# A change to a kernel

A Trainium2 kernel in raw Bass. Each change is traced through the code before it is run; then its result is given, and at the end why.

## The inputs

From the reference program:

~~~python
kernel_name = 'mk_xattn_ffn_d2_seqx_r4_5a370c'
~~~

The reference program's inputs, by name, type and shape:

~~~text
x: float32 [32, 128, 256]
ctx_1024: float32 [32, 128, 256]
mask_BxS_bk1: bool [32, 128]
L0_ffn_w12: float32 [8, 1024, 256]
L0_ffn_w3: float32 [8, 256, 512]
L0_ffn_gate_w: float32 [8, 256]
L1_ffn_w1: float32 [1024, 256]
L1_ffn_b1: float32 [1024]
L1_ffn_w2: float32 [256, 1024]
L1_ffn_b2: float32 [256]
~~~

## The kernel

This version passes the check below. Parts that the changes do not touch are left out, as marked.

~~~python
from contextlib import ExitStack
import concourse.bass as bass
from concourse import mybir
ALU = mybir.AluOpType
ACT = mybir.ActivationFunctionType
DT = mybir.dt
F32, F32R, F16, BF16 = DT.float32, DT.float32r, DT.float16, DT.bfloat16
I32, U32, U8 = DT.int32, DT.uint32, DT.uint8
AX_X = mybir.AxisListType.X
P = 128
T = 32
D = 256
DC = D // P
E = 8
H = 512
HC = H // P
F = 1024
FC = F // P
Q = 4
NQ = T // Q
R = 2 * Q
NR = T // R
NB = 2 * T + E - 1
REGION = T * P + P
SPARE = E * REGION
Z_ROWS = SPARE + (E - 1) * P
ZP = 14
# ... lines 28 to 34 stand in the diff
LN_EPS = 1e-5
RMS_EPS = 1e-6
QUANT_EPS = 1e-5
NEG_BIG = 1e9
Z_SCALE = 1024.0
# ... lines 40 to 46 left out
def after(eng, sem, count):
    if not (isinstance(count, int) and count <= 0):
        eng.wait_ge(sem, count)
# ... lines 50 to 55 left out
class Chain:
    def __init__(self, eng, sem, start):
        self.eng, self.sem, self.start, self.n = eng, sem, start, 0
    def post(self, ins):
        ins.then_inc(self.sem, 1)
        self.n += 1
    def join(self):
        self.eng.wait_ge(self.sem, self.start + self.n)
    def link(self, ins):
        self.post(ins)
        self.join()
def advance(sequence, n):
    for _ in range(n):
        next(sequence, None)
# ... lines 70 to 81 left out
        chain.post(dve.scalar_tensor_tensor(out=u, in0=u, scalar=-0.5, in1=v, op0=ALU.mult, op1=ALU.mult))
        yield
        chain.join()
        chain.post(dve.scalar_tensor_tensor(out=y, in0=u, scalar=1.5, in1=y, op0=ALU.add, op1=ALU.mult))
# ... lines 86 to 98 left out
    chain.post(dve.scalar_tensor_tensor(out=var, in0=a, scalar=0.25, in1=var, op0=ALU.mult, op1=ALU.add))
# ... lines 100 to 102 left out
def at_tile(step, i, k, behind):
    shift, kk = divmod(k - behind, R)
# ... lines 105 to 111 stand in the diff
    whole = ExitStack()
    with whole:
        def sbw(name, shape, dt):
            return whole.enter_context(nc.sbuf_tensor(name, shape, dt))
        def sem(name):
            return whole.enter_context(nc.semaphore(name))
        PS = whole.enter_context(nc.psum_tensor("banks", [P, 8, 512], F32))
        X1 = sbw("x_rows", [P, T, D], F32)
        ident = sbw("ident", [P, P], F32)
# ... lines 121 to 124 left out
        def sbm(name, shape, dt):
            return moe.enter_context(nc.sbuf_tensor(name, shape, dt))
        W12 = sbm("w12_parts", [P, E, 2, DC, 2 * H], F16)
        W3H = sbm("w3_high", [P, E, HC, D], F32R)
        W3L = sbm("w3_low", [P, E, HC, D], F32R)
        blk_inv = sbm("blk_inv", [P, NB], F32)
        blk_exp = sbm("blk_exp", [P, NB], I32)
        blk_row = sbm("blk_row", [P, NB], I32)
# ... lines 133 to 139 stand in the diff
        with nc.Block() as block:
            @block.sync
# ... lines 142 to 160 left out
def raw_w12(W12, w12_raw, e):
    if e == E - 1:
        return w12_raw[:, :]
    return W12[:, e + 1, :, :, :].rearrange("p a c h -> p (a c h)").bitcast(F32)
# ... lines 165 to 171 stand in the diff
    dl = sbm("gaps", [P, T], F32)
    told_in = sbm("told_in", [P, NB, 4], F32)
    blk_code = sbm("blk_code", [P, NB], F32)
    spill = sbm("spill_rows", [P, NB], F32)
    hit, aim, share = (sbm(n, [P, READ], F32) for n in ("hits", "aims", "shares"))
# ... lines 177 to 188 stand in the diff
        ones = sb("ones", [P, P])
        tri = sb("tri", [P, P])
        a1 = sb("route_work1", [P, 8, E])
        a2 = sb("route_work2", [P, 8, E])
        a3 = sb("route_work3", [P, 8, E])
        a4 = sb("route_work4", [P, 8, E])
        ones16 = sb("ones16", [P, P], F16)
        lower16 = sb("lower16", [P, P], F16)
        gT = sb("gate_T", [P, DC, E])
# ... lines 198 to 201 left out
        next_row = sb("next_rows", [P, 2, E])
        put_at = sb("places_in_regions", [P, T, 2], U32)
# ... lines 204 to 218 stand in the diff
        c1 = told[:, :, 1]
        sizes = [E * T, NB * (E + 1), NB * (E + 1), NB, NB, E, E, E]
        over, hot, hot2, be, br, n_e, nblk, bend = (
# ... lines 222 to 231 stand in the diff
        g_in, m_in = sem("gate_in"), sem("mask_in")
        ones_made, made, set_up = sem("ones_made"), sem("constants_made"), sem("set_up")
# ... lines 234 to 241 stand in the diff
        exped, told_put = sem("gap_exped"), sem("told_put")
# ... lines 243 to 251 stand in the diff
                   (26, 32, 10, 16), (32, 32, 16, 22), (32, 32, 22, 28), (32, 32, 28, 32))
        batch_step = {1: 1, 2: 4, 3: 6, 4: 12, 5: 18, 6: 24, 7: 30, 8: 34}
        spans, col_x, col_z, batch_x, batch_z = [], {}, {}, {}, {}
        n = 0
        for b, (x0, x1, z0, z1) in enumerate(batches):
# ... lines 257 to 263 left out
        x_stat_step.update({t - 14: (t, t + 1) for t in range(20, T)})
        z_step = {t: t + 7 if t < 4 else t + 9 for t in range(T - 9)}
# ... lines 266 to 281 stand in the diff
            return raw_w12(W12, w12_raw, e)
        def part12(e, part):
            return part_w12(W12, e, part)
        if True:
            def sync0(sp):
                def load_x(g):
# ... lines 288 to 295 stand in the diff
                    sp.dma_start(W3L[:, e, :, :].bitcast(F32), w3[:, e, :, :]).then_inc(w3_in if e else w3_in0, 16)
                sp.dma_start(gT[:, :, :], gate).then_inc(g_in, 16)
                sp.dma_start(mf[:, :], mask).then_inc(m_in, 16)
# ... lines 299 to 303 left out
                for s in range(T):
                    if s % 2 == 0 and s // 2 + 2 < T // 2:
# ... lines 306 to 319 stand in the diff
                _, tail = nc.values_load_multi_w_load_instructions(
                    tail_row[0:1, :], engines=(mybir.EngineType.SP,), min_val=0, max_val=SPARE - P,
                    skip_runtime_bounds_check_because="a region's first row and its count of rows, at most the number of rows")
                for e in range(E):
                    sp.dma_start(z_rows[bass.ds(tail[e], P), :], zeros).then_inc(tails, 16)
# ... lines 325 to 331 stand in the diff
                pool.wait_ge(ones_made, 2)
                pool.affine_select(out=tri[:, :], in_=ones[:, :], compare_op=ALU.is_ge, fill=0.0,
# ... lines 334 to 337 left out
                pool.tensor_copy(ident16[:, :], ident[:, :]).then_inc(made, 1)
                pool.tensor_copy(ones16[:, :], ones[:, :]).then_inc(made, 1)
# ... lines 340 to 346 left out
                iota(exp_base[:, :], [[REGION, E + 1]], 0)
# ... lines 348 to 353 stand in the diff
                pool.iota(spill[:, :], [[P, NB]], base=0, channel_multiplier=1,
                          allow_small_or_imprecise_dtypes=True).then_inc(made, 1)
                def scatter(t):
                    pool.wait_ge(put, PUT * (route_of[t] + 1))
                    pool.wait_ge(zl_made, t + 1)
                    pool.wait_ge(told_put, pieces_done[route_of[t]])
                    for k in range(2):
                        pool.indirect_dma_start(z_rows[:, :], bass.IndirectOffsetOnAxis(ap=put_at[:, t, k:k + 1], axis=0),
                                                zp[:, t % ZP, :], None).then_inc(scattered[t % ZP], 16)
                for t in range(T):
                    scatter(t)
                pool.wait_ge(w_high, PRE)
                pool.wait_ge(w_low, 3 * PRE)
                pool.sem_inc(w_ready, PRE)
                for k in range(ZP):
                    pool.wait_ge(scattered[k], 32 * len(range(k, T, ZP)))
# ... lines 370 to 373 left out
            def act0(act):
# ... lines 375 to 381 left out
                def high_w(e):
# ... lines 383 to 385 left out
                    a.activation(part12(e, 0), raw12(e), ACT.Copy, scale=wsc[:, e:e + 1]).then_inc(w_high, 1)
                    act.wait_ge(w3_in0, 16)
                    after(act, w3_in, 16 * (E - 1) if e else 0)
# ... lines 389 to 402 stand in the diff
                                 bias=nbi[:, c:c + 1]).then_inc(z_made, 1)
                def high_z(t):
# ... lines 405 to 428 stand in the diff
                    high_w(e)
            def pe0(pe):
                def scores(t):
                    after(pe, sm_made, t - 1)
                    pe.wait_ge(c_in[t // 2 % 2], 16 * (t // 4) + 16)
                    bank = PS[:, t % 2, 0:P]
                    for c in range(DC):
# ... lines 436 to 463 stand in the diff
                    pe.wait_ge(picked, PICK * (r + 1))
                    after(pe, put, PUT * r)
                    bank = PS[:, 7, 0:(tn - t0) * E]
                    pe.matmul(bank[:, 0:(t1 - t0) * E], lower16[:, :], both[:, t0:t1, :].rearrange("p t e -> p (t e)"),
                              start=True, stop=False, skip_group_check=True)
                    for t in range(t0, t1):
                        mm = pe.matmul(bank[:, (t + 1 - t0) * E:], ones16[:, :],
                                       both[:, t:t + 1, :].broadcast_to([P, t1 - t, E]),
# ... lines 472 to 493 stand in the diff
                    if t % Q == 0:
                        dve.wait_ge(rows_in[t // Q], 16)
                    v.bn_stats(stt[:, col_x[t], :], x_row(t)).then_inc(x_stat, 1)
                def mask_scores(t):
                    after(dve, qp_made, t - 1)
                    dve.wait_ge(sc_made, t + 1)
                    v.tensor_tensor(sm[:, t % 2, :], PS[:, t % 2, 0:P], tri[:, :], ALU.mult).then_inc(sm_made, 1)
# ... lines 501 to 506 stand in the diff
                def norms(b):
                    lo, hi = spans[b]
                    x0, x1, z0, z1 = batches[b]
                    if x1 > x0:
                        dve.wait_ge(x_stat, x1)
                    if z1:
                        dve.wait_ge(x1_stat, z1)
# ... lines 514 to 561 left out
                def scale():
# ... lines 563 to 575 left out
                def low_z(t):
                    dve.wait_ge(zh_made, t + 1)
                    v.tensor_tensor(zp[:, t % ZP, D // 2:D].bitcast(F16), z[:, t % 2, :], zp[:, t % ZP, 0:D // 2].bitcast(F16), ALU.subtract)\
                        .then_inc(zl_made, 1)
                def low_w(e):
                    dve.wait_ge(w_high, e + 1)
                    after(dve, w_low, 3 * e - 1 if e else 0)
                    for half in range(2):
                        cols = slice(half * 2 * H, (half + 1) * 2 * H)
                        v.scalar_tensor_tensor(out=part12(e, 1)[:, cols], in0=raw12(e)[:, cols], scalar=wsc[:, e:e + 1],
                                               in1=part12(e, 0)[:, cols], op0=ALU.mult, op1=ALU.subtract).then_inc(w_low, 1)
                    dve.wait_ge(w3_high, e + 1)
                    v.tensor_tensor(W3L[:, e, :, :], W3L[:, e, :, :].bitcast(F32), W3H[:, e, :, :].bitcast(F32),
                                    ALU.subtract).then_inc(w_low, 1)
                def choose(r):
                    t0, t1 = ROUTES[r]
                    n = t1 - t0
                    tt = slice(t0, t1)
                    ch = Chain(dve, picked, PICK * r)
                    rev = rev_e[:, :].unsqueeze(1).broadcast_to([P, n, E])
                    def over_e(a):
                        return a[:, tt].unsqueeze(2).broadcast_to([P, n, E])
                    def pick(logits, top, code, one_hot):
                        ch.join()
                        ch.post(v.tensor_reduce(top[:, tt], logits, AX_X, ALU.max))
                        yield
                        ch.join()
                        ch.post(v.tensor_tensor(a1[:, 0:n, :], logits, over_e(top), ALU.is_equal))
                        yield
                        ch.join()
                        ch.post(v.tensor_tensor(a1[:, 0:n, :], a1[:, 0:n, :], rev, ALU.mult))
                        yield
                        ch.join()
                        ch.post(v.tensor_reduce(code[:, tt], a1[:, 0:n, :], AX_X, ALU.max))
                        yield
                        ch.join()
# ... lines 612 to 623 stand in the diff
                    ch.post(v.tensor_tensor(both[:, tt, :], first[:, tt, :], second[:, tt, :], ALU.add))
                    ch.post(v.tensor_tensor(dl[:, tt], m2[:, tt], m1[:, tt], ALU.subtract))
                    assert ch.n == PICK
                def put_down(r):
                    t0, t1 = ROUTES[r]
                    n = t1 - t0
                    tt = slice(t0, t1)
                    ch = Chain(dve, put, PUT * r)
# ... lines 632 to 648 stand in the diff
                    ends = next_row[:, len(ROUTES) % 2, :]
                    dve.wait_ge(put, PUT * len(ROUTES))
# ... lines 651 to 675 left out
                v.memset(unit[:, :], 0.375).then_inc(set_up, 1)
                dve.wait_ge(set_up, 1)
                for b, (x0, x1, z0, z1) in enumerate(batches):
# ... lines 679 to 685 stand in the diff
                for t in range(Q):
# ... lines 687 to 724 stand in the diff
                for e in range(PRE):
                    low_w(e)
    st = ExitStack()
    with st:
        def sb(name, shape, dt=F32):
            return st.enter_context(nc.sbuf_tensor(name, shape, dt))
        win = sb("w12_of_block", [P, 2, 2, DC, 2 * H], F16)
# ... lines 732 to 738 left out
        win_made = sem("moe_w12_of_block")
        gh_made, gl_made, yo_made, ye_made = (sem("moe_" + n) for n in ("hidden_high", "hidden_low", "y", "ye"))
        told_got, weighed = sem("told_got"), sem("rows_weighed")
        moved_out = scattered
        w_ready, w_steps = sem("moe_experts_ready"), sem("moe_w_steps")
        MOVED = [32 * len(range(k, T, ZP)) for k in range(ZP)]
        def moved(j):
            return MOVED[j % ZP] + 16 * (j // ZP) + 16
# ... lines 747 to 751 left out
        if True:
            def sync1(sp):
                def load(j):
                    after(sp, h2_made, j - ZB + 1)
                    sp.dma_start_transpose(zturn[:, j % ZB, :, :], z_rows[bass.ds(rows[j], P), 0:D].bitcast(F16)).then_inc(z_in[j % ZB], 16)
# ... lines 757 to 764 stand in the diff
                    if j % READ == 0:
# ... lines 766 to 768 left out
            def pool1(pool):
# ... lines 770 to 784 left out
                def hand_out(j):
                    pool.wait_ge(weighed, WEIGH * (j // READ + 1))
                    pool.wait_ge(ye_made, j + 1)
                    after(pool, moved_out[j % ZP], moved(j - ZP) if j >= ZP else 0)
                    pool.indirect_dma_start(token_rows[:, :], bass.IndirectOffsetOnAxis(ap=dest[:, j:j + 1], axis=0),
# ... lines 790 to 796 stand in the diff
                    pool.wait_ge(moved_out[j % ZP], moved(j))
                pool.sem_inc(w_ready, 1)
            def pe1(pe):
# ... lines 800 to 805 left out
                def up(j, u):
                    for half, made in ((0, h1_made), (1, h2_made)):
                        for hc in range(HC):
                            at = half * H + hc * P
                            n = 0
                            for c in range(DC):
                                for zp, wp in ((0, 0), (1, 0), (0, 1)):
                                    k = zp * DC + c
                                    mm = pe.matmul(PS[:, 1 + half + 2 * u, hc * P:(hc + 1) * P],
# ... lines 815 to 817 left out
                        mm.then_inc(made, 1)
                def down(j, u, e):
# ... lines 820 to 822 left out
                    for c in range(HC):
                        for gg, w in ((gh, W3L), (gh, W3H), (gl, W3H)):
                            mm = pe.matmul(PS[:, 6 + u, 0:D], gg[:, u, c * P:(c + 1) * P],
# ... lines 826 to 829 left out
                                may_go_up(j + 2)
# ... lines 831 to 837 stand in the diff
                pe.wait_ge(w_low, 3 * PRE)
# ... lines 839 to 849 left out
            def act1(act):
# ... lines 851 to 856 left out
                def round_g(j, u):
                    after(act, yo_made, j - 1)
# ... lines 859 to 870 stand in the diff
                    u = j % 2
# ... lines 872 to 876 left out
            def dve1(dve):
                v = nc.vector
                def hold(j, u):
# ... lines 880 to 883 left out
                    v.tensor_copy(win[:, u, :, :, :].rearrange("p a c h -> p (a c h)"),
                                  W12[:, bass.ds(e[j % READ], 1), :, :, :].rearrange("p b a c h -> p (b a c h)")).then_inc(win_made, 1)
# ... lines 886 to 891 left out
                def rest_g(j, u):
                    after(dve, yo_made, j - 1)
                    dve.wait_ge(gh_made, j + 1)
                    v.tensor_tensor(gl[:, u, :], g[:, :], gh[:, u, :].bitcast(F32), ALU.subtract).then_inc(gl_made, 1)
                def weigh(b):
# ... lines 897 to 907 left out
                    ch.link(v.tensor_tensor(weight[:, cols], hit[:, 0:n], share[:, 0:n], ALU.mult))
                    assert ch.n == WEIGH
                e = []
                dve.wait_ge(tables, TABLES)
                dve.wait_ge(tails, TAILS)
                dve.wait_ge(w_low, 3 * PRE)
                hold(0, 0)
                hold(1, 1)
                hidden(0, 0)
# ... lines 917 to 946 left out
def layer1(nc, sem, PS, X1, ident, ident16, rowmask, token_rows, cd, ctd, b1, b1_rows, b2, w1, w2, od, steps_done, x_in):
    st = ExitStack()
    with st:
        def sb(name, shape, dt=F32):
            return st.enter_context(nc.sbuf_tensor(name, shape, dt))
# ... lines 952 to 966 left out
        ones = sb("ones_ffn", [P, P])
# ... lines 968 to 984 left out
        c_in = [sem(f"c1_in{k}") for k in range(R)]
# ... lines 986 to 989 left out
        x2_own, x2_stat, norms_made, q_made = (sem("a1_" + n) for n in ("x2", "x2_stat", "norms", "q"))
# ... lines 991 to 1002 left out
        t1 = sb("x_rounded", [P, Q, D])
# ... lines 1004 to 1028 left out
        XT, BT, YS = 7, 6, (5, 0)
# ... lines 1030 to 1033 left out
        def x_row(i, k):
            return X1[:, at(i, k), :].rearrange("p a d -> p (a d)")
        if True:
# ... lines 1037 to 1217 left out
            def tensor(pe):
# ... lines 1219 to 1278 left out
                def up(t):
# ... lines 1280 to 1287 left out
                    for half in range(2):
                        mm = pe.matmul(PS[:, 1 + half, :], ialT[:, t // Q % 2, (t % Q) * P:(t % Q + 1) * P],
                                       b3[:, half * 512:(half + 1) * 512], start=False, stop=True)
                    mm.then_inc(h_made, 1)
                def turn_h(t):
# ... lines 1293 to 1297 left out
                    for c in range(FC):
                        mm = pe.transpose(PS[:, 3 + t % 2, :].bitcast(F16)[:, c * P:(c + 1) * P],
                                          low_half(t2[:, t % Q, c * P:(c + 1) * P]), ident16[:, :])
                    mm.then_inc(ht_made, 1)
                def down(t):
# ... lines 1303 to 1306 left out
                    for c in range(FC):
                        mm = pe.matmul(bank, hT[:, t % 2, c * P:(c + 1) * P], w2q[:, c, :], start=False, stop=(c == FC - 1))
                    mm.then_inc(y_made, 1)
# ... lines 1310 to 1325 left out
                        turn_h(s - 5)
            def vector(dve):
# ... lines 1328 to 1334 stand in the diff
                    dve.wait_ge(x2_own, sums_done[t])
                    v.bn_stats(stt[:, t, :], X1[:, t, :]).then_inc(x2_stat, 1)
                def norms(b):
# ... lines 1338 to 1558 left out
                for s in range(T + LATE):
# ... lines 1560 to 1582 left out
                    advance(chain_x, 1)
                    advance(chain_h, 1)
# ... lines 1585 to 1590 stand in the diff
def kernel(x, ctx_1024, mask_BxS_bk1, L0_ffn_w12, L0_ffn_w3, L0_ffn_gate_w, L1_ffn_w1, L1_ffn_b1, L1_ffn_w2, L1_ffn_b2):
    import numpy as np
    import concourse.bacc as bacc
    from concourse.bass_utils import run_bass_kernel_spmd
    nc = bacc.Bacc("TRN2", target_bir_lowering=False, num_devices=1)
    ctx = np.asarray(ctx_1024)
# ... lines 1597 to 1604 stand in the diff
        "gate": by_chunks(np.asarray(L0_ffn_gate_w)),
        "w1": by_chunks(np.asarray(L1_ffn_w1)),
        "b1": np.asarray(L1_ffn_b1),
# ... lines 1608 to 1619 left out
~~~

## The check

Each version is built for the chip and then run in the instruction-level simulator with its race detector on. The run must end, and the outputs must be finite and agree with the reference within bounds. A version can fail by a data race, a semaphore race, a deadlock, NaN or inf, wrong values, a read of memory that it has not written, or a refusal by the build. The simulator fills memory that was never written with NaN and refuses most reads of bytes that still belong to an earlier tile.

## Change 1, to the kernel above

~~~diff
--- before.py
+++ after.py
@@ -28,7 +28,7 @@
 ZW = 2 * D + 8
 PAD = NB * P
 TOKENS = PAD + 2 * T * P
-PRE = 2
+PRE = 3
 WEIGH = 7
 ZB = 4
 READ = 8
@@ -105,7 +105,7 @@
     ii = i + shift
     if not isinstance(ii, int) or 0 <= ii < NR:
         step(ii, kk)
-def build(nc, x, c_rows, c_turned, mask, w12, w3, gate, w1, b1, w2, b2, out):
+def build(nc, x, turned, c_rows, c_turned, mask, w12, w3, gate, w1, b1, w2, b2, out):
     z_rows = nc.dram_tensor("z_rows", (Z_ROWS, ZW // 2), I32, kind="Internal").ap()
     token_rows = nc.dram_tensor("rows_of_tokens", (TOKENS, D), F32, kind="Internal").ap()
     b1_rows = nc.dram_tensor("b1_part_rows", (2, F), F32, kind="Internal").ap()
@@ -133,7 +133,7 @@
         w12_raw = sbm("w12_last_in", [P, DC * 2 * H], F32)
         wsc = sbm("w12_scale", [P, E], F32)
         first_layer = layer0(nc, sem, sbm, PS, X1, ident, ident16, rowmask, W12, W3H, W3L, w12_raw, wsc, blk_exp,
-                             blk_row, blk_inv, z_rows, token_rows, x, c_turned, gate, mask, w12, w3)
+                             blk_row, blk_inv, z_rows, token_rows, x, turned, gate, mask, w12, w3)
         moe.close()
         second_layer = layer1(nc, sem, PS, X1, ident, ident16, rowmask, token_rows, c_rows, c_turned, b1, b1_rows, b2,
                               w1, w2, out, *first_layer[5:])
@@ -165,7 +165,7 @@
 def part_w12(W12, e, part):
     return W12[:, e, part, :, :].rearrange("p c h -> p (c h)")
 def layer0(nc, sem, sbm, PS, X1, ident, ident16, rowmask, W12, W3H, W3L, w12_raw, wsc, blk_exp, blk_row,
-           blk_inv, z_rows, token_rows, xd, ctd, gate, mask, w12, w3):
+           blk_inv, z_rows, token_rows, xd, turned, gate, mask, w12, w3):
     first = sbm("first", [P, T, E], F16)
     second = sbm("second", [P, T, E], F16)
     pos = sbm("places", [P, T, 2], F32)
@@ -177,12 +177,13 @@
     weight = sbm("row_weights", [P, NB], F32)
     dest = sbm("row_tokens", [P, NB], U32)
     shift = sbm("shift", [P, E + 1], F32)
+    nil = sbm("zero_rows", [P, ZW // 2], F32)
     st = ExitStack()
     with st:
         def sb(name, shape, dt=F32):
             return st.enter_context(nc.sbuf_tensor(name, shape, dt))
-        cT = sb("c_T", [P, Q, DC * P])
-        work = sb("work", [P, 7 * D + 2 * E])
+        cT = W12[:, 0, :, :, :].rearrange("p a c h -> p (a c h)").bitcast(F32).rearrange("p (q d) -> p q d", q=Q)
+        work = sb("work", [P, 7 * D + Q * E])
         stt = sb("moments_in", [P, 2 * T, 6])
         msum, mdif, var, rst, tmp, nsc, nbi, unit = (sb(n, [P, 2 * T]) for n in (
             "mean_sums", "mean_gaps", "vars", "rstds", "tmps", "norm_scales", "norm_biases", "units"))
@@ -204,15 +205,18 @@
         tail_row = sb("tail_row", [P, E], I32)
         edge_t = sb("edges", [P, T])
         blk_j = sb("block_id", [P, NB])
-        y, z, zT = (work[:, 2 * D * n:2 * D * (n + 1)].rearrange("p (u d) -> p u d", u=2) for n in range(3))
-        sm = work[:, 6 * D:7 * D].rearrange("p (u s) -> p u s", u=2)
+        y = work[:, 0:Q * (D + E)].rearrange("p (u d) -> p u d", u=Q)
+        z = work[:, Q * (D + E):Q * (D + E) + 2 * D].rearrange("p (u d) -> p u d", u=2)
+        sm = work[:, 6 * D + Q * E:7 * D + Q * E].rearrange("p (u s) -> p u s", u=2)
         zp = sb("z_parts", [P, ZP, ZW // 2], I32)
         ss = sb("square_sums", [P, 2 * E])
         tot = sb("total", [P, E])
         ti = sb("exponent", [P, E], I32)
         tj = sb("exponent_inv", [P, E], I32)
         winv = sb("w12_unscale", [P, E])
-        LG = sb("logits", [P, 8, E])
+        LG = sb("logits", [P, T, E])
+        xg = sb("x_by_gate", [P, T, E])
+        gmean = sb("gate_means", [P, E])
         both = sb("both", [P, T, E], F16)
         m1, m2, c2 = (sb(n, [P, T]) for n in ("max1", "max2", "code2"))
         told = sb("told", [P, T, 4])
@@ -222,10 +226,9 @@
             work[:, sum(sizes[:n]):sum(sizes[:n + 1])] for n in range(len(sizes)))
         over = over.rearrange("p (e t) -> p e t", e=E)
         hot, hot2 = (a.rearrange("p (j e) -> p j e", e=E + 1) for a in (hot, hot2))
-        zeros = cT[:, 0:2, :].rearrange("p a d -> p (a d)").bitcast(I32)[:, 0:ZW // 2]
+        zeros = nil[:, :].bitcast(I32)
         rows_in = [sem(f"x_in{g}") for g in range(NQ)]
-        laid_out = sem("x_laid_out")
-        LAID_OUT = 16 * (NQ + 1)
+        zeroed = sem("second_rows_zeroed")
         c_in = [sem("c_in0"), sem("c_in1")]
         w12_in = [sem(f"w12_in{e}") for e in range(E)]
         w3_in0, w3_in = sem("w3_in0"), sem("w3_in")
@@ -234,8 +237,10 @@
         x_stat, y_made, norms_made = sem("x_stat"), sem("y_made"), sem("norms_made")
         sc_made, sm_made, qp_made, x1_made, x1_stat = (sem(n) for n in (
             "scores_made", "scores_masked", "qproj_made", "x1_made", "x1_stat"))
-        z_made, zh_made, zl_made, zt_made, zt_kept, lg_made = (sem(n) for n in (
-            "z_made", "z_high_made", "z_low_made", "zt_made", "zt_kept", "logits_made"))
+        z_made, zh_made, zl_made, lg_made = (sem(n) for n in (
+            "z_made", "z_high_made", "z_low_made", "logits_made"))
+        g_summed, xg_made, xg_kept, yg_made, gap_made = (sem(n) for n in (
+            "gate_summed", "x_by_gate_made", "x_by_gate_kept", "y_by_gate_made", "gaps_scaled"))
         picked, ranked, put, tables = sem("picked"), sem("ranked"), sem("places_put"), sem("block_tables")
         scattered = [sem(f"z_scattered{k}") for k in range(ZP)]
         zeros_made, tails = sem("zeros_made"), sem("tails_zeroed")
@@ -243,9 +248,9 @@
         squared, totalled, scaled = sem("w12_squared"), sem("w12_totalled"), sem("w12_scaled")
         w_high, w3_high, w_low = sem("w12_high"), sem("w3_high"), sem("w_low")
         SCALE = 9
-        SET_UP = 9
+        SET_UP = 10
         NORM = 17
-        PICK, PUT = 14, 7
+        PICK, PUT = 13, 7
         TABLES = 18
         TAILS = 16 * (E + 1)
         batches = ((0, 4, None, None), (4, 8, None, None), (8, 16, None, None), (16, 20, 0, 4), (20, 26, 4, 10),
@@ -266,16 +271,16 @@
         z_step.update({T - 9 + n: T + n // 2 for n in range(4)})
         z_step.update({T - 5 + n: T + 2 + (n + 1) // 2 for n in range(5)})
         z_tiles = {s: [t for t in z_step if z_step[t] == s] for s in range(T + 12)}
-        ROUTES = ((0, 4), (4, 8), (8, 13), (13, 18), (18, 23), (23, 28), (28, 32))
+        ROUTES = ((0, 4), (4, 10), (10, 16), (16, 22), (22, 28), (28, 32))
+        route_end = [t1 for t0, t1 in ROUTES]
         pieces = []
         for t0, t1 in ROUTES:
             cuts = [t0] + [t for t in range(t0 + 1, t1) if t % ZP == 0] + [t1]
             pieces.append(list(zip(cuts[:-1], cuts[1:])))
         pieces_done = [sum(len(p) for p in pieces[:r + 1]) for r in range(len(ROUTES))]
         route_of = {t: r for r, (t0, t1) in enumerate(ROUTES) for t in range(t0, t1)}
-        last_z = [z_step[t1 - 1] for t0, t1 in ROUTES]
-        STEPS = last_z[-1] + 8
-        SQUARE0 = 9
+        STEPS = T + 6
+        SQUARE0 = 14
         def x_row(t):
             return X1[:, t, :]
         def raw12(e):
@@ -288,8 +293,9 @@
                     sp.dma_start(X1[:, Q * g:Q * g + Q, :], xd[:, Q * g:Q * g + Q, :]).then_inc(rows_in[g], 16)
                 def load_c(h):
                     after(sp, sc_made, 2 * h - 2)
+                    after(sp, xg_made, h - 1)
                     u = h % 2
-                    sp.dma_start(cT[:, 2 * u:2 * u + 2, :], ctd[:, 2 * h:2 * h + 2, :]).then_inc(c_in[u], 16)
+                    sp.dma_start(cT[:, 2 * u:2 * u + 2, :], turned[:, 2 * h:2 * h + 2, :]).then_inc(c_in[u], 16)
                 def load_w12(e):
                     sp.dma_start(raw12(e), w12[:, e, :]).then_inc(w12_in[e], 16)
                 def load_w3(e):
@@ -306,14 +312,9 @@
                         load_c(s // 2 + 2)
                     if s in (2, 3, 4, 5):
                         load_x(s + 2)
-                    if 4 <= s < 4 + 2 * E:
-                        (load_w3 if s % 2 else load_w12)(s // 2 - 2)
-                by_token = token_rows[PAD:, :].rearrange("(n t p) d -> p n t d", n=2, p=P)
-                for g in range(NQ):
-                    sp.wait_ge(x1_made, Q * g + Q)
-                    sp.dma_start(by_token[:, 0, Q * g:Q * g + Q, :], X1[:, Q * g:Q * g + Q, :]).then_inc(laid_out, 16)
+                    if 8 <= s < 8 + 2 * E:
+                        (load_w3 if s % 2 else load_w12)(s // 2 - 4)
                 sp.wait_ge(zeros_made, 1)
-                sp.dma_start(by_token[:, 1, :, :], cT[:, 0:1, :].broadcast_to([P, T, D])).then_inc(laid_out, 16)
                 sp.dma_start(z_rows[SPARE:, :].rearrange("(n p) d -> p n d", p=P),
                              zeros.unsqueeze(1).broadcast_to([P, E - 1, ZW // 2])).then_inc(tails, 16)
                 sp.wait_ge(tables, 2)
@@ -325,7 +326,6 @@
                 for k in range(ZP):
                     sp.wait_ge(scattered[k], 32 * len(range(k, T, ZP)))
                 sp.wait_ge(tails, TAILS)
-                sp.wait_ge(laid_out, LAID_OUT)
             def pool0(pool):
                 pool.memset(ones[:, :], 1.0).then_inc(ones_made, 1)
                 pool.memset(ident[:, :], 0.0).then_inc(ones_made, 1)
@@ -348,6 +348,7 @@
                 iota(next_row[:, 0, :], [[REGION, E]], 0)
                 iota(edge_t[:, :], [[P, T]], 0)
                 iota(blk_j[:, :], [[1, NB]], 0)
+                pool.memset(nil[:, :], 0.0).then_inc(zeros_made, 1)
                 pool.memset(told[:, :, 3], 0.0).then_inc(made, 1)
                 pool.iota(told[:, :, 0], [[P, T]], base=PAD + T * P, channel_multiplier=1,
                           allow_small_or_imprecise_dtypes=True).then_inc(made, 1)
@@ -389,14 +390,13 @@
                     a.activation(W3H[:, e, :, :].rearrange("p c d -> p (c d)"),
                                  W3L[:, e, :, :].bitcast(F32).rearrange("p c d -> p (c d)"), ACT.Copy).then_inc(w3_high, 1)
                 def make_y(t):
-                    after(act, qp_made, t - 1)
+                    after(act, qp_made, t - (Q - 1))
                     act.wait_ge(norms_made, NORM * (batch_x[t] + 1))
                     c = col_x[t]
-                    a.activation(y[:, t % 2, :], x_row(t), ACT.Identity, scale=nsc[:, c:c + 1],
+                    a.activation(y[:, t % Q, 0:D], x_row(t), ACT.Identity, scale=nsc[:, c:c + 1],
                                  bias=nbi[:, c:c + 1]).then_inc(y_made, 1)
                 def make_z(t):
                     after(act, zl_made, t - 1)
-                    after(act, zt_made, t - 1)
                     act.wait_ge(norms_made, NORM * (batch_z[t] + 1))
                     c = col_z[t]
                     a.activation(z[:, t % 2, :], x_row(t), ACT.Identity, scale=nsc[:, c:c + 1],
@@ -405,24 +405,18 @@
                     after(act, scattered[t % ZP], 32 * (t // ZP))
                     act.wait_ge(z_made, t + 1)
                     a.activation(zp[:, t % ZP, 0:D // 2].bitcast(F16), z[:, t % 2, :], ACT.Copy).then_inc(zh_made, 1)
-                def keep_zt(t):
-                    after(act, lg_made, t - 1)
-                    act.wait_ge(zt_made, t + 1)
-                    a.activation(zT[:, t % 2, :], PS[:, 4 + t % 2, 0:D], ACT.Copy).then_inc(zt_kept, 1)
                 def exp_gaps(r):
                     t0, t1 = ROUTES[r]
-                    act.wait_ge(picked, PICK * (r + 1))
+                    act.wait_ge(gap_made, r + 1)
                     a.activation(told[:, t0:t1, 2], dl[:, t0:t1], ACT.Exp).then_inc(exped, 1)
                 for s in range(STEPS):
-                    if s - 6 in last_z:
-                        exp_gaps(last_z.index(s - 6))
                     if s < T:
                         make_y(s)
                     for t in z_tiles[s]:
                         make_z(t)
                         high_z(t)
-                    for t in z_tiles.get(s - 1, ()):
-                        keep_zt(t)
+                    if s - 3 in route_end:
+                        exp_gaps(route_end.index(s - 3))
                     if SQUARE0 <= s < SQUARE0 + 2 * E:
                         square(s - SQUARE0)
                 for e in range(PRE):
@@ -436,28 +430,24 @@
                         chunk = cT[:, t % Q, c * P:(c + 1) * P]
                         pe.matmul(bank, chunk, chunk, start=(c == 0), stop=False)
                     pe.matmul(bank, ident16[:, :], ident16[:, :], start=False, stop=True).then_inc(sc_made, 1)
+                def gate_x(t):
+                    n = t // 2
+                    after(pe, xg_kept, n - 1)
+                    pe.wait_ge(c_in[n % 2], 16 * (n // 2) + 16)
+                    for u in range(2):
+                        for c in range(DC):
+                            mm = pe.matmul(PS[:, 4 + n % 2, u * E:(u + 1) * E],
+                                           cT[:, (t + u) % Q, (DC + c) * P:(DC + c + 1) * P], gT[:, c, :],
+                                           start=(c == 0), stop=(c == DC - 1))
+                    mm.then_inc(xg_made, 1)
                 def product(t):
                     after(pe, x1_made, t - 1)
+                    after(pe, lg_made, t - 1)
+                    pe.wait_ge(yg_made, t // 2 + 1)
                     pe.wait_ge(sm_made, t + 1)
                     pe.wait_ge(y_made, t + 1)
-                    pe.matmul(PS[:, 2 + t % 2, 0:D], sm[:, t % 2, :], y[:, t % 2, :], start=True, stop=True)\
+                    pe.matmul(PS[:, 2 + t % 2, 0:D + E], sm[:, t % 2, :], y[:, t % Q, :], start=True, stop=True)\
                         .then_inc(qp_made, 1)
-                def turn_z(t):
-                    after(pe, zt_kept, t - 1)
-                    pe.wait_ge(z_made, t + 1)
-                    for c in range(DC):
-                        mm = pe.transpose(PS[:, 4 + t % 2, c * P:(c + 1) * P], z[:, t % 2, c * P:(c + 1) * P], ident[:, :])
-                    mm.then_inc(zt_made, 1)
-                def logits(t):
-                    r = route_of[t]
-                    t0 = ROUTES[r][0]
-                    if t == t0 and r:
-                        pe.wait_ge(picked, PICK * (r - 1) + 1)
-                    pe.wait_ge(zt_kept, t + 1)
-                    for c in range(DC):
-                        mm = pe.matmul(PS[:, 6, (t - t0) * E:(t - t0 + 1) * E], zT[:, t % 2, c * P:(c + 1) * P],
-                                       gT[:, c, :], start=(c == 0), stop=(c == DC - 1))
-                    mm.then_inc(lg_made, 1)
                 def rank(r):
                     t0, t1 = ROUTES[r]
                     tn = t1 + 1
@@ -472,22 +462,24 @@
                                        start=False, stop=(t == t1 - 1), skip_group_check=True)
                     mm.then_inc(ranked, 1)
                 pe.wait_ge(made, 14)
+                pe.wait_ge(g_in, 16)
+                for c in range(DC):
+                    mm = pe.matmul(PS[:, 7, 0:E], ones[:, :], gT[:, c, :], start=(c == 0), stop=(c == DC - 1))
+                mm.then_inc(g_summed, 1)
                 pe.wait_ge(set_up, SET_UP)
                 for s in range(STEPS):
                     if s < T:
                         scores(s)
+                    if s < T and s % 2 == 0:
+                        gate_x(s)
                     if 1 <= s <= T:
                         product(s - 1)
-                    for t in z_tiles.get(s - 2, ()):
-                        logits(t)
-                    for t in z_tiles.get(s - 1, ()):
-                        turn_z(t)
                     if s == T + 2:
                         pe.wait_ge(sm_made, T)
                         pe.wait_ge(squared, 2 * E)
                         pe.matmul(PS[:, 0, 0:2 * E], ones[:, :], ss[:, :], start=True, stop=True).then_inc(totalled, 1)
-                    if s - 5 in last_z:
-                        rank(last_z.index(s - 5))
+                    if s - 2 in route_end:
+                        rank(route_end.index(s - 2))
             def dve0(dve):
                 v = nc.vector
                 def x_moments(t):
@@ -501,6 +493,26 @@
                 def add_product(t):
                     dve.wait_ge(qp_made, t + 1)
                     v.tensor_tensor(x_row(t), PS[:, 2 + t % 2, 0:D], x_row(t), ALU.add).then_inc(x1_made, 1)
+                def keep_xg(t):
+                    n = t // 2
+                    dve.wait_ge(xg_made, n + 1)
+                    v.tensor_copy(xg[:, t:t + 2, :], PS[:, 4 + n % 2, 0:2 * E].rearrange("p (t e) -> p t e", e=E)).then_inc(xg_kept, 1)
+                def gate_y(t):
+                    after(dve, qp_made, t - 2)
+                    dve.wait_ge(xg_kept, t // 2 + 1)
+                    dve.wait_ge(norms_made, NORM * (batch_x[t + 1] + 1))
+                    c = col_x[t]
+                    v.tensor_tensor(y[:, t % Q:t % Q + 2, D:D + E], xg[:, t:t + 2, :],
+                                    nsc[:, c:c + 2].unsqueeze(2).broadcast_to([P, 2, E]), ALU.mult).then_inc(yg_made, 1)
+                def add_logits(t):
+                    v.tensor_tensor(LG[:, t, :], PS[:, 2 + t % 2, D:D + E], xg[:, t, :], ALU.add).then_inc(lg_made, 1)
+                def scale_gaps(r):
+                    z0, z1 = ROUTES[r]
+                    b = batch_z[z0]
+                    c = col_z[z0]
+                    dve.wait_ge(picked, PICK * (r + 1))
+                    dve.wait_ge(norms_made, NORM * (b + 1))
+                    v.tensor_tensor(dl[:, z0:z1], dl[:, z0:z1], nsc[:, c:c + z1 - z0], ALU.mult).then_inc(gap_made, 1)
                 def x1_moments(t):
                     dve.wait_ge(x1_made, t + 1)
                     v.bn_stats(stt[:, col_z[t], :], x_row(t)).then_inc(x1_stat, 1)
@@ -612,12 +624,10 @@
                         ch.post(v.tensor_tensor(one_hot[:, tt, :], rev, over_e(code), ALU.is_equal))
                         yield
                     dve.wait_ge(lg_made, t1)
-                    ch.post(v.tensor_copy(LG[:, 0:n, :], PS[:, 6, 0:n * E].rearrange("p (t e) -> p t e", e=E)))
-                    yield
-                    yield from pick(LG[:, 0:n, :], m1, c1, first)
+                    yield from pick(LG[:, tt, :], m1, c1, first)
                     ch.join()
                     ch.post(v.scalar_tensor_tensor(out=a2[:, 0:n, :], in0=first[:, tt, :], scalar=-HUGE,
-                                                   in1=LG[:, 0:n, :], op0=ALU.mult, op1=ALU.add))
+                                                   in1=LG[:, tt, :], op0=ALU.mult, op1=ALU.add))
                     yield
                     yield from pick(a2[:, 0:n, :], m2, c2, second)
                     ch.join()
@@ -632,17 +642,27 @@
                     base_e = next_row[:, r % 2, :].unsqueeze(1).broadcast_to([P, n, E])
                     dve.wait_ge(ranked, r + 1)
                     ch.join()
-                    ch.link(v.tensor_tensor(a3[:, 0:n, :], PS[:, 7, 0:n * E].rearrange("p (t e) -> p t e", e=E), base_e,
+                    ch.post(v.tensor_tensor(a3[:, 0:n, :], PS[:, 7, 0:n * E].rearrange("p (t e) -> p t e", e=E), base_e,
                                             ALU.add))
+                    yield
                     for k, hot_k in enumerate((first, second)):
-                        ch.link(v.tensor_tensor(a4[:, 0:n, :], hot_k[:, tt, :], a3[:, 0:n, :], ALU.mult))
-                        ch.link(v.tensor_reduce(pos[:, tt, k], a4[:, 0:n, :], AX_X, ALU.add))
+                        ch.join()
+                        ch.post(v.tensor_tensor(a4[:, 0:n, :], hot_k[:, tt, :], a3[:, 0:n, :], ALU.mult))
+                        yield
+                        ch.join()
+                        ch.post(v.tensor_reduce(pos[:, tt, k], a4[:, 0:n, :], AX_X, ALU.add))
+                        yield
+                    ch.join()
                     ch.post(v.tensor_copy(put_at[:, tt, :], pos[:, tt, :]))
                     ch.post(v.tensor_tensor(next_row[:, (r + 1) % 2, :], PS[:, 7, n * E:(n + 1) * E], next_row[:, r % 2, :], ALU.add))
                     assert ch.n == PUT
+                def put_told(r):
                     dve.wait_ge(exped, r + 1)
                     for p0, p1 in pieces[r]:
                         slots = slice(p0 % ZP, p0 % ZP + p1 - p0)
+                        if p1 > ZP:
+                            for t in range(p0, p1):
+                                dve.wait_ge(scattered[t % ZP], 32 * (t // ZP))
                         v.tensor_copy(zp[:, slots, D:ZW // 2].bitcast(F32), told[:, p0:p1, :]).then_inc(told_put, 1)
                 def block_tables():
                     ch = Chain(dve, tables, 0)
@@ -679,7 +699,12 @@
                     if z1:
                         v.memset(unit[:, col_z[z0]:col_z[z1 - 1] + 1], 0.375 * Z_SCALE).then_inc(set_up, 1)
                 dve.wait_ge(g_in, 16)
-                v.tensor_scalar(gT[:, :, :], gT[:, :, :], 1.0 / Z_SCALE, None, ALU.mult).then_inc(set_up, 1)
+                dve.wait_ge(g_summed, 1)
+                v.tensor_scalar(gmean[:, :], PS[:, 7, 0:E], 1.0 / (D * Z_SCALE), None, ALU.mult).then_inc(set_up, 1)
+                dve.wait_ge(set_up, SET_UP - 2)
+                v.scalar_tensor_tensor(out=gT[:, :, :], in0=gT[:, :, :], scalar=1.0 / Z_SCALE,
+                                       in1=gmean[:, :].unsqueeze(1).broadcast_to([P, DC, E]), op0=ALU.mult,
+                                       op1=ALU.subtract).then_inc(set_up, 1)
                 dve.wait_ge(m_in, 16)
                 v.tensor_scalar(rowmask[:, :], mf[:, :], -NEG_BIG, NEG_BIG, ALU.mult, ALU.add).then_inc(set_up, 1)
                 dve.wait_ge(set_up, SET_UP)
@@ -687,38 +712,44 @@
                     x_moments(t)
                 advance(norms(0), NORM)
                 dve.wait_ge(made, 14)
-                norm_links = choice_links = iter(())
+                norm_links = choice_links = put_links = iter(())
+                def links():
+                    advance(norm_links, 1)
+                    advance(choice_links, 1)
+                    advance(put_links, 1)
                 for s in range(STEPS):
-                    if s in batch_step.values():
-                        norm_links = norms([b for b in batch_step if batch_step[b] == s][0])
-                    if s - 6 in last_z:
-                        put_down(last_z.index(s - 6))
-                    if s - 3 in last_z:
-                        choice_links = choose(last_z.index(s - 3))
+                    b = [b for b in batch_step if batch_step[b] == s]
+                    norm_links = norms(b[0]) if b else iter(())
+                    if s - 1 in route_end:
+                        choice_links = choose(route_end.index(s - 1))
                     if s < T:
                         mask_scores(s)
-                    advance(norm_links, 1)
-                    advance(choice_links, 1)
+                    if s - 3 in route_end:
+                        put_links = put_down(route_end.index(s - 3))
+                    links()
+                    if s < T and s % 2 == 0:
+                        keep_xg(s)
+                        links()
                     for t in range(*x_stat_step.get(s, (0, 0))):
                         x_moments(t)
-                        advance(norm_links, 1)
-                        advance(choice_links, 1)
+                        links()
+                    if s < T and s % 2 == 0:
+                        gate_y(s)
                     if 1 <= s <= T:
                         add_product(s - 1)
-                    advance(norm_links, 1)
-                    advance(choice_links, 1)
+                        links()
+                        add_logits(s - 1)
                     for t in z_tiles.get(s - 1, ()):
                         low_z(t)
-                        advance(norm_links, 1)
-                        advance(choice_links, 1)
+                        links()
                     if 2 <= s <= T + 1:
                         x1_moments(s - 2)
                     for _ in range(NORM):
-                        advance(norm_links, 1)
-                        if s - 4 in last_z or s > T:
-                            advance(choice_links, 1)
-                    if s == T:
-                        v.memset(cT[:, 0:2, :], 0.0).then_inc(zeros_made, 1)
+                        links()
+                    if s - 2 in route_end:
+                        scale_gaps(route_end.index(s - 2))
+                    if s - 3 in route_end:
+                        put_told(route_end.index(s - 3))
                     if s == T + 3:
                         scale()
                 block_tables()
@@ -757,8 +788,18 @@
                 def load_told(j):
                     sp.dma_start(told_in[:, j, :], z_rows[bass.ds(rows[j], P), D:ZW // 2].bitcast(F32)).then_inc(told_got, 16)
                 rows = []
+                by_token = token_rows[PAD:, :].rearrange("(n t p) d -> p n t d", n=2, p=P)
+                def lay_out(g):
+                    sp.dma_start(by_token[:, 0, Q * g:Q * g + Q, :], X1[:, Q * g:Q * g + Q, :]).then_inc(rows_in[g], 16)
+                sp.wait_ge(x1_made, T)
+                lay_out(0)
+                lay_out(1)
                 sp.wait_ge(tables, TABLES)
                 for j in range(NB):
+                    if 2 <= j < NQ:
+                        lay_out(j)
+                    if j == NQ:
+                        sp.dma_start(by_token[:, 1, :, :], nil[:, 0:D].unsqueeze(1).broadcast_to([P, T, D])).then_inc(zeroed, 16)
                     if j % READ == 0:
                         rows += block_values(mybir.EngineType.SP, blk_row, j, Z_ROWS - P)
                     load(j)
@@ -790,7 +831,9 @@
                                             X1[:, j % T, :], None, compute_op=ALU.add).then_inc(moved_out[j % ZP], 16)
                 for e in range(PRE, E):
                     prepare(e)
-                pool.wait_ge(laid_out, LAID_OUT)
+                for g in range(NQ):
+                    pool.wait_ge(rows_in[g], 32)
+                pool.wait_ge(zeroed, 16)
                 for j in range(NB):
                     hand_out(j)
                 for j in range(NB - ZP, NB):
@@ -831,7 +874,8 @@
                     mm.then_inc(yo_made, 1)
                 pe.wait_ge(sm_made, T)
                 pe.wait_ge(x1_made, T)
-                pe.wait_ge(zt_kept, T)
+                pe.wait_ge(lg_made, T)
+                pe.wait_ge(xg_kept, T // 2)
                 pe.wait_ge(scaled, SCALE)
                 pe.wait_ge(picked, PICK * len(ROUTES))
                 pe.wait_ge(w3_high, PRE)
@@ -859,12 +903,14 @@
                     act.wait_ge(g_made, j + 1)
                     a.activation(gh[:, u, :], g[:, :], ACT.Copy).then_inc(gh_made, 1)
                 def keep_y(j, u):
-                    after(act, moved_out[(j - T) % ZP], moved(j - T) if j >= T else 0)
+                    if j < T:
+                        act.wait_ge(rows_in[j // Q], 32)
+                    else:
+                        act.wait_ge(moved_out[(j - T) % ZP], moved(j - T))
                     act.wait_ge(weighed, WEIGH * (j // READ + 1))
                     act.wait_ge(yo_made, j + 1)
                     a.activation(X1[:, j % T, :], PS[:, 6 + u, 0:D], ACT.Copy, scale=weight[:, j:j + 1]).then_inc(ye_made, 1)
                 act.wait_ge(tables, TABLES)
-                act.wait_ge(laid_out, LAID_OUT)
                 silu(0, 0)
                 round_g(0, 0)
                 for j in range(NB):
@@ -1328,7 +1374,7 @@
                 dve.wait_ge(steps_done, E + 1)
                 v = nc.vector
                 def sum_own(t):
-                    dve.wait_ge(x_in[t // Q], 32)
+                    dve.wait_ge(x_in[t // Q], 48)
                     dve.wait_ge(r_in[t % R], 16 * (t // R) + 16)
                     v.tensor_tensor(X1[:, t, :], X1[:, t, :], rows[:, t % RB, :], ALU.add).then_inc(x2_own, 1)
                 def moments_x(t):
@@ -1585,6 +1631,8 @@
     return sync, gpsimd, scalar, tensor, vector
 def by_rows(a):
     return a.transpose(1, 0, 2)
+def by_columns(a):
+    return a.reshape(T, P, DC, P).transpose(3, 0, 2, 1).reshape(P, T, DC * P)
 def by_chunks(a):
     o, d = a.shape
     return a.reshape(o, d // P, P).transpose(2, 1, 0)
@@ -1597,8 +1645,9 @@
     w12, w3 = np.asarray(L0_ffn_w12), np.asarray(L0_ffn_w3)
     laid = {
         "x": by_rows(np.asarray(x)),
+        "ctx_and_x_turned": np.concatenate([by_columns(ctx), by_columns(np.asarray(x))], axis=2),
         "ctx_rows": by_rows(ctx),
-        "ctx_turned": ctx.reshape(T, P, DC, P).transpose(3, 0, 2, 1).reshape(P, T, DC * P),
+        "ctx_turned": by_columns(ctx),
         "mask": np.asarray(mask_BxS_bk1).astype(np.uint8).T,
         "w12": w12.reshape(E, 2 * H, DC, P).transpose(3, 0, 2, 1).reshape(P, E, DC * 2 * H),
         "w3": w3.reshape(E, D, HC, P).transpose(3, 0, 2, 1),
~~~

### Trace

1. Hunks in order.
 - PRE 2→3.
 - `turned` input threaded through build, layer0 and the `laid` dict.
 - `nil` added [P,260] F32.
 - cT becomes a view of W12[:,0]; `work` relaid (y four slots of 264, z, sm).
 - LG becomes [P,T,E]; xg and gmean are new; `zeros` is nil.
 - Semaphores laid_out, zt_made, zt_kept leave; zeroed, g_summed, xg_made, xg_kept, yg_made, gap_made arrive.
 - SET_UP 10, PICK 13, ROUTES six pieces, STEPS T+6, SQUARE0 14.
 - SP: load_c, load times, layout moved to sync1.
 - Pool: nil memset. ACT: y ring, exp_gaps. PE: gate_x, wider product, no turn_z or logits.
 - DVE: gate helpers, link schedule, put_told.
 - Second phase: rows_in waits of 32; layer 1 waits 48.

2. Shape of cT. W12[:,0] is 2·2·1024 F16 = 8192 B = 2048 F32, so q=4 gives 512 columns: 256 of ctx, 256 of x. `raw12(e)` is W12[:,e+1] or w12_raw, so no weight load touches expert 0. The first printed writer of that slot is high_w(0) after the ACT loop, `scale=wsc`. Its first waits are left out; wsc comes from scale(), which follows the totalled matmul at PE step 34, behind every scores and gate_x. The Trainium skill states that matmuls complete in program order, so that chain covers cT's reads. Where `square` puts its elementwise output is also left out, and no guess is made.

3. Refill of cT. load_c(3) overwrites tiles 2 and 3: waits sc_made ≥ 4 and `xg_made, h - 1` = 2. gate_x(2) is the second increment and reads tiles 2,3. Last, h=15 waits 28 and 14. Closed on both readers.

4. work: y 0–1056, z 1056–1568, sm 1568–1824, and the width is 7·256+32 = 1824. Tables need 256+639·2+142+24 = 1700. Before block_tables DVE has waited qp_made 32 (y, sm reads) and zh_made 32 (z reads by ACT).

5. Gate set-up. PE waits made 14 and g_in, sums gT into bank 7, g_summed. DVE's set_up increments: unit 1, six z batches, gmean = 8 = SET_UP-2; gT and rowmask make 10. PE uses the rescaled gT only after set_up 10. Does made depend on DVE? Printed pool waits only ones_made; no cycle shows. Bank 7 is next written by rank(0), after picked.

6. Mathematics. gT becomes (g − mean)/1024, so the mean term drops. y·g = nsc·(x·g), which gate_y writes. Product columns D..D+E plus xg give x1·g; the positive scale nsc of z is applied to gaps only, and the choice of maxima is unaffected by it. nsc for z holds Z_SCALE, cancelling 1/1024.

7. Banks. scores 0/1, product 2/3 (264 F32 fits), gate_x 4/5, rank 7. product(5) overwrites bank 3 of tile 3: lg_made ≥ 4 and x1_made ≥ 4, the tile 3 reads. gate_x n=3 reuses bank 5 of n=1: xg_kept ≥ 2. In gate_x, u=1's start clears bits of u=0, whose group is complete already, so its data stays.

8. y ring. make_y(4) waits qp_made 1, gate_y(4) waits qp_made 2: tiles 0 and 1 consumed. product waits `yg_made, t // 2 + 1` and y_made. gate_y slots are 0–1 or 2–3, and col_x pairs stay in one batch since batch bounds are even.

9. Choice schedule. Route ends 4,10,16,22,28,32: choose at 5,11,17,23,29,33; gaps and rank at +2; put_down, exp, put_told at +3. PICK: 5+5+1+2 = 13. PUT: 1+4+2 = 7. Discarding norm_links each step is safe because `for _ in range(NORM)` supplies 17 links within it. z batches 3..8 run at 6,12,18,24,30,34, exactly the scale_gaps steps, and equal the ROUTES ranges, so nsc columns are contiguous. choose(0) waits lg_made 4, issued at step 4.

10. Could exp block a ring of waits? DVE step 7 put_told waits exped from ACT step 7, which needs make_y(7) (qp_made 4), make_z(0) (norms at DVE 6) and gap_made at DVE 6. rank(0) is PE step 6 and needs picked from DVE 5. No edge points forward in time.

11. zp ring. Pieces (0,4)(4,10)(10,14)(14,16)(16,22)(22,28)(28,32). (22,28) at step 31 waits scatters 8..13; scatter(13) needs low_z at 23 and told at 19. (28,32) at 35 waits 64 on slots 0..3, i.e. scatters 14..17, told at 25 latest. Last z tiles are at step 36, low_z at 37 = STEPS-1. z slot reuse: zl_made t-1 covers tile t-2; the removed zt_made belonged to the removed transpose.

12. Layout move. sync1 waits x1_made T, lays groups 0,1, then 2..7 at j=2..7 and zeros at j=8. keep_y(8) needs rows_in[2]=32, issued before load(2), which needs no h2. SP reaches j=8 needing h2_made 4, which needs no keep_y. No printed cycle. X1 overwrite is held by `act.wait_ge(rows_in[j // Q], 32)`.

13. rows_in: 16 from load, 16 from lay_out; layer 1's former 32 gains the same 16, hence 48. The earlier 16 landed before x_stat, so waits are unambiguous. Pool waits zeroed and all groups before its last sem_inc, which orders layer 1; the total stays PRE+(E−PRE)+1 = E+1, if prepare adds one each (left out).

14. PRE=3: low_w(2) waits w_high 3 and w_low 5; PE and DVE wait 9. raw12(1) is W12[:,2], overwritten by high_w(2), whose guard line is left out but is indexed by e and already served e=1.

15. nil: pool memset, zeros_made 1, SP waits it; nil lives beyond phase one. Space: phase one loses 4096 and gains 64+768+1024+32+1040, net down 1168 B. Phase two gains 1040; its total cannot be formed, but its printed buffers look smaller than phase one's.

16. Operands: gate_x and product are F32 on PE; keep_xg and add_logits read one PSUM tensor each; gmean is broadcast from SBUF. `laid` order x, turned, rows matches build. All legal as printed.

17. No fault follows from the printed lines. The riskiest access is high_w(0) writing over cT; it is closed through `totalled` and scale. Residual doubts are the hidden square scratch, the hidden prepare and phase-two space. The forecast is that the version passes.

Verdict before the run: it passes the check (chance of passing: 77 in 100).

### Result

The version failed with a data race.

~~~text
RaceCondition: Single-core race (core 0)
WRITE(w12_of_block) without proper synchronization with prior op READ(z_parts) that updates z_scattered0 to 96, but this WRITE only waited on z_scattered0 >= 64. The prior op is SDMA packets on SWDGE queue 0 (qPoolDynamic) engines 0,1,2,3,4,5,6,7,8,9,10,11,12,13,14,15 (#57 on engine 0).
Prior Instruction I-1807 :  PL DMACopy out=[dt.int32@z_rows_set:[[260, 34688], [1, 260]]] in=[dt.int32@z_parts_set:[[3640, 128], [1, 260]], dt.uint32@places_in_regions_set+57:[[64, 128], [1, 1]], R[Pool_last_index_1805]] queue=qPoolDynamic mode=Copy oob_is_err=True cce_op=AluOpType.bypass single_packet=False ant_dge_precooked=False  update:S[z_scattered0]+=16
Current Instruction I-15062 : DVE TensorCopy out=[dt.float16@w12_of_block_set+4096:[[8192, 128], [1, 4096]]] in=[dt.float16@w12_parts_set:R[DVE_tmp_15067][[32768, 128], [1, 4096]]]  update:S[moe_w12_of_block]++1
~~~

## Trying a fix

No step of the trace compares phase-two addresses with the shortened first phase. The message's read is scatter(28)'s second DMA: `put_at` index 28·2+1 = 57, slot 28 mod 14 = 0, third pair, count 96. The write is `hold(1, 1)`: offset 4096 F16 is u=1, bytes 8192 to 16384 of `win`. DVE's 64 comes from `put_told`; tables, tails and w_low imply no finished last scatter. Moving `cT` out of `sb` set it off: printed buffers before `zp` summed to 18304 B, beyond `win`; now they sum to 14272 B, plus left-out ones. `put_at`, the DMA's index source, likely moved under `win` too. DVE must see every slot's full count before `hold`; SP and Pool wait themselves, and ACT's phase-two writes likely follow SP's loads. Waiting in `dve1` keeps the change.

~~~diff
--- before.py
+++ after.py
@@ -957,4 +957,6 @@
                 dve.wait_ge(tables, TABLES)
                 dve.wait_ge(tails, TAILS)
+                for k in range(ZP):
+                    dve.wait_ge(moved_out[k], MOVED[k])
                 dve.wait_ge(w_low, 3 * PRE)
                 hold(0, 0)
~~~

MOVED is 96 for slots 0 to 3 and 64 for the rest, all 64 scatters, so `hold` follows every read of `zp` and `put_at`. No ring arises: the scatters need only DVE work of `dve0`. Later increments come from `hand_out`, after `weighed` and `ye_made`, so they follow these waits. No space is added. The remaining risk is a second fault in the later, partly hidden phases: the moved layout, `prepare`, or layer 1's counts. Chance of passing: 77 in 100.

The patched version passed the check.

The patched version was not run on a chip, but the run confirms that the patch cures the fault. Printed shapes sum to 18300 B and 14268 B, not "18304 B" and "14272 B". That ACT follows SP's loads guesses at left-out lines. `hold(0, 0)` fills the lower 8192 B, below `put_at` and `zp`, so its wait is more than needed; `hold(1, 1)` is the copy that needs it.

## Why change 1 failed

The rule, from the Trainium skill's DMA page, is that only the full count of a DMA's completion semaphore shows that the DMA is done. Before the change, the buffers up to `lower16` alone summed to 17472 B, beyond the 16384 B of `win`. That layout, not a printed wait, kept `win` clear of `put_at` and `zp`. A chip has the same missing order: a late scatter could read expert weights as z rows.

The trace in hindsight. Step 15 stops short, though its sum is right. "Phase one loses 4096 and gains ... net down 1168 B" treats the move as a question of room only, and never asks which address each later buffer gets or what the second phase places there. The sum also mixes `nil`, which lies in `sbm`, with `LG`, `xg` and `gmean`, which come after `zp`; the shift that matters is 4096 − 64 = 4032 B.

Step 11 found the decisive number, "waits 64 on slots 0..3", but tested it only against reuse inside the ring. It did not ask who waits for the last scatters, tiles 18 to 31. SP and Pool do at the end of layer 0's first phase, in `sync0` and `pool0`; the waits printed in `dve1` ahead of `hold(0, 0)` do not. Setting that beside `win`, the first buffer, and adding up the printed shapes ahead of `zp` showed the danger, though a few shapes are hidden.

Step 17 therefore ranked the wrong access as riskiest, and its forecast of a pass was false. The patched version adds the wait that step 11 did not look for.

To carry over. When a change moves or resizes a buffer in a stack whose addresses a later phase reuses, recompute which old buffers each new one now covers. Check that each new write is ordered, by waits or explicit drains of its own engine or through another engine that waited or drained, after every earlier access to them, and for a DMA, as for the scatters here, after its full completion count.
